# A change to a kernel

A Trainium2 kernel in raw Bass. Each change is traced through the code before it is run; then its result is given, and at the end why.

## The reference

~~~python
import numpy as np
import jax
import jax.numpy as jnp
def _softmax(x, axis=-1):
    return jax.nn.softmax(x, axis=axis)
def _gelu(x):
    return jax.nn.gelu(x, approximate=True)
def _silu(x):
    return jax.nn.silu(x)
def _sigmoid(x):
    return jax.nn.sigmoid(x)
def _layernorm(x, axis=-1, eps=1e-05):
    m = jnp.mean(x, axis=axis, keepdims=True)
    v = jnp.var(x, axis=axis, keepdims=True)
    return (x - m) / jnp.sqrt(v + eps)
def _scatter_add(tgt, idx, src, axis=0):
    return tgt.at[idx].add(src)
def _segment_sum(src, seg, n):
    return jax.ops.segment_sum(src, seg, n)
kernel_name = 'mk_adj_preln_d2_adj_r2_5b7474'
def setup_inputs(seed: int=0):
    np.random.seed(seed)
    _w = jnp.asarray
    def _rec_inputs():
        import jax
        import jax.numpy as jnp
        _gk = jax.random.key(seed)
        x = -0.000929 + 1 * jax.random.normal(jax.random.fold_in(_gk, 1), (4096, 128), jnp.float32)
        _w = (1.0 + jnp.arange(4096, dtype=jnp.float32)) ** (-0.5)
        _w = _w / _w.mean()
        _pij = jnp.clip(0.000976562 * _w[:, None] * _w[None, :], 0.0, 1.0)
        _a = jax.random.uniform(jax.random.fold_in(_gk, 2), (4096, 4096)) < _pij
        adj = _a.astype(jnp.int32)
        return (x, adj)
    x, adj = _rec_inputs()
    def _L0_gnn_setup():
        import jax, jax.numpy as jnp
        import numpy as np
        NEG_INF = -9000000000000000.0
        ALPHA = 0.2
        key = jax.random.key(seed)
        k1, k2, k3, k4 = jax.random.split(key, 4)
        N, F_IN, H, D = (4096, 128, 4, 32)
        h = jax.random.normal(k1, (N, F_IN), dtype=jnp.float32)
        adj = jax.random.randint(k2, (N, N), 0, 2, dtype=jnp.int32)
        W = jax.random.normal(k3, (F_IN, H * D), dtype=jnp.float32) * (1.0 / np.sqrt(F_IN))
        a = jax.random.normal(k4, (1, H, 2 * D), dtype=jnp.float32)
        return {'h': h, 'adj': adj, 'W': W, 'a': a}
    _L0_gnn_all = _L0_gnn_setup()
    _L0_gnn_in = {k: v for k, v in _L0_gnn_all.items() if k in ('W', 'a')}
    del _L0_gnn_all
    def _L1_gnn_setup():
        import jax, jax.numpy as jnp
        import numpy as np
        from jax import lax
        N = 4096
        D = 128
        CHUNK = 128
        key = jax.random.key(seed)
        k1, k2 = jax.random.split(key)
        x = jax.random.normal(k1, (N, D), dtype=jnp.float32)
        adj = jax.random.randint(k2, (N, N), 0, 2, dtype=jnp.int32)
        return {'x': x, 'adj': adj}
    _L1_gnn_all = _L1_gnn_setup()
    _L1_gnn_in = {k: v for k, v in _L1_gnn_all.items() if k in ()}
    del _L1_gnn_all
    return {'x': x, 'adj': adj, 'L0_gnn_W': _L0_gnn_in['W'], 'L0_gnn_a': _L0_gnn_in['a']}
def reference(x, adj, L0_gnn_W, L0_gnn_a):
    import jax
    import jax.numpy as jnp
    def _L0_gnn_ref(h, adj, W, a):
        import jax, jax.numpy as jnp
        import numpy as np
        NEG_INF = -9000000000000000.0
        ALPHA = 0.2
        N = h.shape[0]
        H = a.shape[1]
        D = a.shape[2] // 2
        Wh = (h @ W).reshape(N, H, D)
        a_src = a[0, :, :D]
        a_dst = a[0, :, D:]
        s_src = jnp.einsum('nhd,hd->nh', Wh, a_src)
        s_dst = jnp.einsum('nhd,hd->nh', Wh, a_dst)
        e = s_src[:, None, :] + s_dst[None, :, :]
        e = jnp.where(e >= 0, e, ALPHA * e)
        e = jnp.where(adj[:, :, None] > 0, e, NEG_INF)
        attention = jax.nn.softmax(e, axis=1)
        h_prime = jnp.einsum('ijh,jhd->ihd', attention, Wh)
        return jax.nn.elu(h_prime.reshape(N, H * D))
    def _L1_gnn_ref(x, adj):
        import jax, jax.numpy as jnp
        import numpy as np
        from jax import lax
        N = 4096
        D = 128
        CHUNK = 128
        n, d = x.shape
        neg = jnp.finfo(x.dtype).min
        adj_chunks = adj.reshape(n // CHUNK, CHUNK, n)
        def step(carry, a):
            mask = a != 0
            masked = jnp.where(mask[:, :, None], x[None, :, :], neg)
            m = jnp.max(masked, axis=1)
            has_nbr = jnp.any(mask, axis=1)
            out = jnp.where(has_nbr[:, None], m, jnp.zeros((), x.dtype))
            return (carry, out)
        _, out = lax.scan(step, None, adj_chunks)
        return out.reshape(n, d)
    h = jnp.maximum(_layernorm(x, axis=-1), 0.0)
    x = x + _L0_gnn_ref(h, adj, L0_gnn_W, L0_gnn_a)
    h = jnp.maximum(_layernorm(x, axis=-1), 0.0)
    x = x + _L1_gnn_ref(h, adj)
    return x
_drawn_inputs = setup_inputs
def setup_inputs(seed=0):
    import zlib
    import numpy as np
    out = dict(_drawn_inputs(seed))
    spreads = {}
    factors = {}
    for name, (base, spread) in spreads.items():
        noise = np.random.default_rng([zlib.crc32(name.encode()), seed]).standard_normal(out[name].shape)
        drawn = base * np.exp(spread * noise) if base else spread * noise
        out[name] = jnp.asarray(drawn.astype(out[name].dtype))
    for name, factor in factors.items():
        out[name] = (out[name] * factor).astype(out[name].dtype)
    return out
~~~

## The kernel

This version passes the check below. Parts that the changes do not touch are left out, as marked.

~~~python
from contextlib import ExitStack
import concourse.bass as bass
from concourse import mybir
F32 = mybir.dt.float32
I32 = mybir.dt.int32
I16 = mybir.dt.int16
BF16 = mybir.dt.bfloat16
F16 = mybir.dt.float16
ALU = mybir.AluOpType
ACT = mybir.ActivationFunctionType
AX = mybir.AxisListType.X
P = 128
ALPHA = 0.2
NEG_INF = -9000000000000000.0
EPS = 1e-05
class Chain:
    def __init__(self, eng, sem, base=0):
        self.eng, self.sem, self.base, self.n = eng, sem, base, 0
    def step(self, ins):
        self.n += 1
        ins.then_inc(self.sem, 1)
        self.eng.wait_ge(self.sem, self.base + self.n)
def general_path(nc, x, adj, W, a, out):
    N, D = x.shape
    H = a.shape[1]
    HD = a.shape[2] // 2
    T = N // P
    TG = 4
    NGRP = T // TG
    WX = D + 2 * H
    x_v = x.rearrange("(t p) d -> p t d", p=P)
    out_v = out.rearrange("(t p) d -> p t d", p=P)
    with ExitStack() as top:
        def sb(name, shape, dt=F32):
            return top.enter_context(nc.sbuf_tensor(name, shape, dt))
        ps = top.enter_context(nc.psum_tensor("ps", [P, 8, 512], F32))
        ident = sb("ident", [P, P])
        wx = sb("wx", [P, WX])
# ... lines 39 to 57 left out
        def layernorm(tag, load_x):
            with ExitStack() as ctx:
                def sem(name):
                    return ctx.enter_context(nc.semaphore(f"{tag}_{name}"))
# ... lines 62 to 68 left out
                def _(sp):
                    if load_x:
                        sp.dma_start(wx[:, 0:D], W).then_inc(w_in, 16)
                        sp.dma_start(abc[:, :], a.rearrange("o h k -> o (h k)").broadcast_to([P, 2 * D])).then_inc(w_in, 16)
                        sp.dma_start(xs[:, :, :], x_v).then_inc(x_in, 16)
                @block.gpsimd
                def _(pool):
                    if load_x:
                        nc.gpsimd.memset(ident[:, :], 0.0).then_inc(id0, 1)
                        pool.wait_ge(id0, 1)
                        nc.gpsimd.affine_select(out=ident[:, :], in_=ident[:, :], compare_op=ALU.not_equal, fill=1.0,
                                                base=0, pattern=[[-1, P]], channel_multiplier=1).then_inc(id1, 1)
                G = 8
                NC_ = T // G
# ... lines 83 to 134 left out
                def _(pe):
# ... lines 136 to 153 left out
                    if load_x:
                        for h in range(H):
                            for c in range(N // 512):
# ... lines 157 to 159 left out
                                nc.tensor.matmul(ps[:, 6 + c % 2, :], wab[:, h, :], hT[:, c * 512:(c + 1) * 512],
                                                 start=True, stop=True).then_inc(mm_done, 1)
        def dense_attention():
            with ExitStack() as ctx:
                def sem(name):
                    return ctx.enter_context(nc.semaphore(f"g0_{name}"))
# ... lines 166 to 169 left out
                C = T // 4
                STEPS = 2 + H * 6 + 4
                @block.sync
                def _(sp):
                    with sp.Fori(0, T) as t:
                        sp.wait_ge(tile_done, t + 1)
                        sp.dma_start(adjt[:, :], adj[bass.ds(t * P, P), :]).then_inc(adj_in, 16)
                @block.vector
                def _(dve):
                    nc.vector.memset(hp[:, :], 0.0).then_inc(tile_done, 1)
                    dve.wait_ge(tile_done, 1)
                    with dve.Fori(0, T) as t:
# ... lines 182 to 185 left out
                        for h in range(H):
# ... lines 187 to 190 left out
                            ch.step(nc.vector.tensor_tensor(u[:, :], u[:, :], negm[:, :], ALU.add))
                            nc.vector.tensor_reduce(nmax[:, h:h + 1], u[:, :], AX, ALU.max, negate=True).then_inc(e_ready, 1)
                            dve.wait_ge(p_ready, t * H + h + 1)
                            ch.step(nc.vector.reciprocal(rinv[:, h:h + 1], rsum[:, h:h + 1]))
                            dve.wait_ge(acc_done, t * H + h + 1)
                            ch.step(nc.vector.tensor_scalar(hp[:, h * HD:(h + 1) * HD], ps[:, 4, 0:HD], rinv[:, h:h + 1], None, ALU.mult))
                        xt = xs[:, bass.ds(t, 1), :].rearrange("p o d -> p (o d)")
                        nc.vector.tensor_scalar(u[:, 0:D], hp[:, :], 0.0, None, ALU.min).then_inc(elu_in, 1)
                        dve.wait_ge(elu_out, t + 1)
                        ch.step(nc.vector.scalar_tensor_tensor(out=u[:, 0:D], in0=hp[:, :], scalar=0.0, in1=u[:, D:2 * D], op0=ALU.max, op1=ALU.add))
                        ch.step(nc.vector.tensor_scalar(u[:, 0:D], u[:, 0:D], -1.0, None, ALU.add))
                        ch.step(nc.vector.tensor_scalar(hp[:, :], xt, 1.0, None, ALU.mult))
                        ch.step(nc.vector.tensor_tensor(hp[:, :], hp[:, :], u[:, 0:D], ALU.add))
                        nc.vector.tensor_scalar(xt, hp[:, :], 1.0, None, ALU.mult).then_inc(tile_done, 1)
                        dve.wait_ge(tile_done, t + 2)
                @block.scalar
                def _(act):
                    with act.Fori(0, T) as t:
                        for h in range(H):
                            act.wait_ge(e_ready, t * H + h + 1)
                            nc.scalar.activation(u[:, :], u[:, :], ACT.Exp, bias=nmax[:, h:h + 1],
                                                 accum_out=rsum[:, h:h + 1]).then_inc(p_ready, 1)
                            for c in range(C):
                                n = h * C + c
                                act.wait_ge(pT_done, t * (H * C) + n + 1)
                                nc.scalar.copy(pT[:, n % 2, :], ps[:, n % 2, :]).then_inc(pT_ready, 1)
                        act.wait_ge(elu_in, t + 1)
                        nc.scalar.activation(u[:, D:2 * D], u[:, 0:D], ACT.Exp).then_inc(elu_out, 1)
# ... lines 219 to 223 left out
                            def transposes(c):
                                n = h * C + c
                                for k in range(4):
                                    last = nc.tensor.transpose(ps[:, n % 2, k * P:(k + 1) * P],
                                                               u[:, (c * 4 + k) * P:(c * 4 + k + 1) * P], ident[:, :])
                                last.then_inc(pT_done, 1)
# ... lines 230 to 242 left out
        def dense_max():
            with ExitStack() as ctx:
                def sem(name):
                    return ctx.enter_context(nc.semaphore(f"g1_{name}"))
                NB = 4
# ... lines 248 to 252 left out
                def _(sp):
                    with sp.Fori(0, N // NB) as i:
                        for b in range(NB):
                            sp.wait_ge(copied, i * NB + NB)
                            sp.dma_start(tb[:, b, :].bitcast(I32), adj[bass.ds(i * NB + b, 1), :].broadcast_to([P, N])).then_inc(mask_in[b], 16)
                    sp.wait_ge(summed, T)
                    sp.dma_start(out_v, hn[:, :, :]).then_inc(out_done, 16)
                    sp.wait_ge(out_done, 16)
                @block.vector
                def _(dve):
                    nc.vector.memset(pooled[:, 0:NB], 0.0).then_inc(copied, NB)
                    dve.wait_ge(copied, NB)
                    with dve.Fori(0, N // NB) as i:
                        for b in range(NB):
                            dve.wait_ge(mask_in[b], i * 16 + 16)
                            nc.vector.memset(pooled[:, NB:NB + 1], 0.0)
                            nc.vector.tensor_tensor_reduce(out=u[:, :], in0=hT[:, :], in1=tb[:, b, :].bitcast(I32), scale=1.0, scalar=0.0,
                                                           op0=ALU.mult, op1=ALU.max, accum_out=pooled[:, b:b + 1]).then_inc(row_done, 1)
                            dve.wait_ge(row_done, i * NB + b + 1)
                        nc.vector.tensor_scalar(outT[:, bass.ds(i * NB, NB)], pooled[:, 0:NB], 1.0, None, ALU.mult).then_inc(copied, NB)
                        dve.wait_ge(copied, i * NB + 2 * NB)
                    for t in range(T):
# ... lines 275 to 277 left out
                def _(pe):
                    pe.wait_ge(copied, N + NB)
                    for t in range(T):
                        if t >= 4:
                            pe.wait_ge(summed, t - 3)
                        nc.tensor.transpose(ps[:, t % 4, 0:P], outT[:, t * P:(t + 1) * P], ident[:, :]).then_inc(tr_done, 1)
# ... lines 284 to 287 left out
def edge_batches(tiles):
    blocks = {1: 11, 2: 9, 3: 7, 4: 7, 5: 6, 6: 6}
    def unit(t):
        b = blocks.get(t, 5 if t < 11 else 4 if t < 21 else 3)
        return (t, 0, 1, 24 if t < 4 else 16, 8 if t < 4 else 4, b)
    hubs = [(0, r, 8, 32, 4, 3) for r in range(8)]
    cuts = [1, 2, 4, 7, 11, 16, 21, 27, tiles]
    return [hubs[0:4], hubs[4:8]] + [[unit(t) for t in range(a, b)] for a, b in zip(cuts, cuts[1:])]
BITS = 8
BIG = 1e30
# ... lines 298 to 302 left out
        self.unit0, self.size, self.at, self.block0, self.free_after = [], [], [], [], []
# ... lines 304 to 331 left out
    def whole(self, k):
        return [] if k == 0 or not 0 <= k < self.nb else [0, 1] if k == 1 else [k]
    def tiles(self, k):
        return sorted({u[0] for j in self.whole(k) for u in self.batches[j]})
def edge_path(nc, x, adj, W, a, out, top, missed):
    N, D = x.shape
    H = a.shape[1]
    HD = a.shape[2] // 2
    T = N // P
    WX = D + 2 * H
    C = N // BITS
    plan = Plan(T)
    RING = plan.ring
    NV, NB, NBT = plan.n, plan.blocks, plan.nb
    MAXB = max(g[5] for g in plan.groups)
    MW = 7
    NA = 4
    wh_table = nc.dram_tensor("wh_table", [N, WX], F32).ap()
    h1_table = nc.dram_tensor("h1_table", [N, D], F32).ap()
# ... lines 351 to 354 left out
    def sb(name, shape, dt=F32):
        return top.enter_context(nc.sbuf_tensor(name, shape, dt))
    ps = top.enter_context(nc.psum_tensor("psf", [P, 8, 512], F32))
    ident = sb("identf", [P, P])
    identb = sb("identb", [P, P], BF16)
    iota = sb("iota", [P, MAXB * P], I16)
    xs = sb("xsf", [P, T, D])
    idx = sb("idx", [P, NB], I32)
    meta = sb("meta", [P, NB, 3])
    kq = sb("kq", [P, NB])
    rowq = sb("rowq", [P, NB])
    last_q = sb("last_q", [P, NB])
    keep = sb("keep", [P, NB])
    def edge_attention():
      with ExitStack() as ctx:
        def sbl(name, shape, dt=F32):
            return ctx.enter_context(nc.sbuf_tensor(name, shape, dt))
        def sem(name):
            return ctx.enter_context(nc.semaphore(name))
        U = max(len(b) for b in plan.batches)
        XW = max(len(b) * (b[0][3] + MW) for b in plan.batches)
        SK = max(sum(u[5] for u in b) * b[0][3] for b in plan.batches)
        UK = max(len(b) * b[0][3] for b in plan.batches)
        SIZE = max(plan.size)
        adjt = sbl("adjf", [P, NA, N // 2], I32)
        adjb = sbl("adjb", [P, 2, N], BF16)
        Rm = sbl("Rm", [P, RING, P], BF16)
        OQ = sbl("OQ", [P, RING, P])
        G = sbl("G", [P, RING, WX])
        ge = sbl("ge", [P, 2, MAXB * P], BF16)
        hn = G[:, 0:T, 0:D]
        whsum = G[:, 40:44, 0:D]
        hTb = OQ[:, 0:8, :]
        whx = OQ[:, 28:28 + -(-T * WX // P), :].rearrange("p a b -> p (a b)")[:, 0:T * WX].rearrange("p (t w) -> p t w", w=WX)
        tri = sbl("tri", [P, P])
        packw = sbl("packw", [P, BITS, P], BF16)
# ... lines 391 to 396 left out
        X = sbl("X", [P, 2, XW])
        Xb = sbl("Xb", [P, 3, XW], BF16)
        s_all = sbl("s_all", [P, T, H])
        wd = sbl("wd", [P, 2, U, 64])
        wi = sbl("wi", [P, UK], I32)
        cand = sbl("cand", [P, UK * BITS], I32)
        valid = sbl("valid", [P, 3, UK])
        endr = sbl("endr", [P, U])
        eq = sbl("eq", [P, 2, SK], BF16)
        sq = sbl("sq", [P, RING, H])
        jq = sbl("jq", [P, 5, SIZE])
        e = sbl("e", [P, RING, H])
        dq = sbl("dq", [P, RING, H])
        E2 = sbl("E2", [P, SK * H])
# ... lines 411 to 425 left out
        mwh = sbl("mwh", [P, D])
        stats = sbl("stats", [P, T, 6])
        agg = sbl("agg", [P, T, 2])
        veps = sbl("veps", [P, T])
        rstd = sbl("rstd", [P, T])
        half = sbl("half", [P, T])
        wx = sbl("wxf", [P, WX])
        abc = OQ[:, 24:26, :].rearrange("p a b -> p (a b)")
        wa = OQ[:, 26:28, :].rearrange("p a b -> p (a b)").rearrange("p (h s d) -> p h s d", h=H, s=2)
        w_in, x_in = sem("w_in"), [sem(f"x_in{c}") for c in range(4)]
        adj_in = [sem(f"adj_in{b}") for b in range(NA)]
        adj_bf, packed, words_used = sem("adj_bf"), sem("packed"), sem("words_used")
        consts, pchain, chain = sem("consts"), sem("pchain"), sem("chain")
# ... lines 439 to 454 left out
            oq_n.append(oq_n[-1] + -(-plan.size[k] // 8))
        gat_need, tot = [], [0, 0]
        for k in range(NBT):
            tot[k % 2] += 16 * plan.size[k]
            gat_need.append(tot[k % 2])
        POINTS = 4
        NCONST = 1 + BITS + 6 + 1
        def taken(k, j):
            if k < 0:
                return len(plan.batches[0])
            if k + 1 >= NBT:
                return plan.n
            return plan.unit0[k + 1] + len(plan.batches[k + 1]) * (j + 1) // POINTS
        def words_free(k, j):
            n = taken(k, j)
            return min(max([t for t in range(T) if plan.last[t] < n], default=-1) + 2, T - 1)
        @block.sync
        def _(sp):
            sp.dma_start(wx[:, 0:D], W).then_inc(w_in, 16)
            sp.dma_start(abc[:, :], a.rearrange("o h k -> o (h k)").broadcast_to([P, 2 * D])).then_inc(w_in, 16)
            for c in range(4):
                g = slice(c * T // 4, (c + 1) * T // 4)
                sp.dma_start(xs[:, g, :], x_v[:, g, :]).then_inc(x_in[c], 16)
            def load_adj(m):
                if m >= NA:
                    sp.wait_ge(adj_bf, m - NA + 1)
                t, c = m // 2, (m % 2) * (N // 2)
                sp.dma_start(adjt[:, m % NA, :], adj[t * P:(t + 1) * P, c:c + N // 2]).then_inc(adj_in[m % NA], 16)
# ... lines 483 to 487 left out
        def _(pool):
            ch = Chain(pool, pchain)
            ch.step(nc.gpsimd.memset(ident[:, :], 0.0))
            nc.gpsimd.affine_select(out=ident[:, :], in_=ident[:, :], compare_op=ALU.not_equal, fill=1.0,
                                    base=0, pattern=[[-1, P]], channel_multiplier=1).then_inc(ident_ready, 1)
            nc.gpsimd.memset(half[:, :], -0.5).then_inc(consts, 1)
            for k in range(BITS):
                nc.gpsimd.memset(maskk[:, k:k + 1], (1 << (9 + k)) + C - 1).then_inc(consts, 1)
            nc.gpsimd.iota(cnum[:, :], pattern=[[1, C]], base=0, channel_multiplier=0,
                           allow_small_or_imprecise_dtypes=True).then_inc(consts, 1)
            nc.gpsimd.memset(ones_b[:, :], 1.0).then_inc(consts, 1)
            nc.gpsimd.iota(qpos[:, :], pattern=[[P, MAXB]], base=0, channel_multiplier=1,
                           allow_small_or_imprecise_dtypes=True).then_inc(consts, 1)
            nc.gpsimd.iota(iota[:, :], pattern=[[1, MAXB * P]], base=0, channel_multiplier=0,
                           allow_small_or_imprecise_dtypes=True).then_inc(consts, 1)
            nc.gpsimd.iota(rown[:, :], pattern=[[0, 1]], base=1, channel_multiplier=1,
                           allow_small_or_imprecise_dtypes=True).then_inc(consts, 1)
            nc.gpsimd.memset(avg[:, :], 1.0 / N).then_inc(consts, 1)
            ch.step(nc.gpsimd.memset(tri[:, :], 1.0))
            nc.gpsimd.affine_select(out=tri[:, :], in_=tri[:, :], compare_op=ALU.is_gt, fill=0.0,
                                    base=0, pattern=[[1, P]], channel_multiplier=-1).then_inc(consts, 1)
            pool.wait_ge(consts, NCONST)
            for c in range(4):
                g = slice(c * T // 4, (c + 1) * T // 4)
                pool.wait_ge(var0_ready, c + 1)
                nc.gpsimd.tensor_tensor(rstd[:, g], veps[:, g], half[:, g], ALU.pow).then_inc(rstd0_ready, 1)
            for g in range(1, T // 4):
                pool.wait_ge(whx_ready, 4 * g + 4)
# ... lines 516 to 519 left out
            for k in range(NBT + 4):
# ... lines 521 to 530 left out
                if tl:
                    pool.wait_ge(var1_ready, tl[-1] + 1)
                    g = slice(tl[0], tl[-1] + 1)
                    nc.gpsimd.tensor_tensor(rstd[:, g], veps[:, g], half[:, g], ALU.pow).then_inc(rstd1_ready, 1)
        @block.scalar
        def _(act):
            def convert(t):
                if t >= T:
                    return
                for m in (2 * t, 2 * t + 1):
                    act.wait_ge(adj_in[m % NA], 16 * (m // NA + 1))
                    if m % 2 == 0 and t >= 2:
                        act.wait_ge(packed, t - 1)
                    c = (m % 2) * (N // 2)
                    nc.scalar.activation(adjb[:, t % 2, c:c + N // 2], adjt[:, m % NA, :], ACT.Copy,
                                         accum_out=rc[:, t, m % 2:m % 2 + 1]).then_inc(adj_bf, 1)
            def wh_out(g):
                act.wait_ge(mm0_done, g + 1)
                if g % 2 == 0:
                    act.wait_ge(rstd0_ready, g // 2 + 1)
                for k in range(4):
                    t = 4 * g + k
                    w = ps[:, 2 + 2 * (g % 2) + k // 2, (k % 2) * WX:(k % 2 + 1) * WX]
                    nc.scalar.activation(whx[:, t, :], w, ACT.Copy, scale=rstd[:, t:t + 1]).then_inc(whx_ready, 1)
            def store_wh(g):
                act.wait_ge(whx_ready, 4 * g + 4)
                act.dma_start(wh_v[:, 4 * g:4 * g + 4, :], whx[:, 4 * g:4 * g + 4, :]).then_inc(wh_stored, 16)
# ... lines 558 to 573 left out
            def convert_to(last):
                nonlocal converted
                while converted < min(last, T - 1):
                    converted += 1
                    convert(converted)
            convert_to(words_free(-1, POINTS - 1) + 2)
            for k in range(NBT + 3):
# ... lines 581 to 588 left out
                for j in plan.whole(k - 2):
                    act.wait_ge(d_ready, j + 1)
                    bl = slice(plan.at[j], plan.at[j] + plan.size[j])
                    nc.scalar.activation(G[:, bl, D:D + H], dq[:, bl, :], ACT.Exp).then_inc(p_ready, 1)
                convert_to(words_free(k, 1) + 2)
                f = k - 3
# ... lines 595 to 619 left out
        def _(pe):
            pe.wait_ge(consts, NCONST)
            def pack(t):
                if t >= T:
                    return
                pe.wait_ge(adj_bf, 2 * t + 2)
                if t >= 2:
                    pe.wait_ge(words_used, plan.last[t - 2] + 1)
                o = ps[:, t % 2, :]
                for k in range(BITS):
                    nc.tensor.matmul(o, packw[:, k, :], adjb[:, t % 2, k * C:(k + 1) * C], start=(k == 0), stop=False)
                nc.tensor.matmul(o, ones_b[:, :], cnum[:, :], start=False, stop=True).then_inc(packed, 1)
            def means():
                pe.wait_ge(summed, T // 4 - 1)
                for k in range(4):
                    last = nc.tensor.matmul(ps[:, 7, 0:D], avg[:, :], whsum[:, k, :], start=(k == 0), stop=(k == 3))
                last.then_inc(mean_done, 1)
            pe.wait_ge(ident_ready, 1)
            pe.wait_ge(wx_ready, 2)
            for g in range(T // 4 + 1):
# ... lines 640 to 656 left out
                if g == 3:
                    pe.wait_ge(consts, NCONST)
                    pe.wait_ge(packw_ready, BITS + 1)
                if g in (3, 6):
                    pack(g // 3 - 1)
# ... lines 662 to 664 left out
            def pack_to(last):
                nonlocal packs
                while packs < last:
                    packs += 1
                    pack(packs)
            for k in range(NBT + 2):
                K = plan.batches[min(k, NBT - 1)][0][3]
                if k < NBT:
                    pe.wait_ge(x_ready, k + 1)
                    nu = len(plan.batches[k])
                    Xk = X[:, k % 2, 0:nu * (K + MW)].rearrange("p (u w) -> p u w", u=nu)
                    nc.tensor.matmul(ps[:, 2, 512 - nu:512], tri[:, :], Xk[:, :, K + 1], start=True, stop=True).then_inc(off_done, 1)
                pack_to(words_free(k, 0))
                if plan.whole(k - 2):
# ... lines 679 to 734 left out
        def _(dve):
            ch = Chain(dve, chain)
            step = ch.step
            V = nc.vector
            def mark(ins):
                ch.n += 1
                ins.then_inc(chain, 1)
                return ch.n
            def need(n):
                dve.wait_ge(chain, n)
            def spread(ap, n, k):
                return ap.rearrange("p (b o) -> p b o", o=1).broadcast_to([P, n, k])
            dve.wait_ge(ident_ready, 1)
            for k in range(BITS):
                V.tensor_scalar(packw[:, k, :], ident[:, :], float(1 << (9 + k)), None, ALU.mult).then_inc(packw_ready, 1)
            V.tensor_copy(identb[:, :], ident[:, :]).then_inc(packw_ready, 1)
            dve.wait_ge(w_in, 32)
# ... lines 752 to 754 left out
            need(n)
            V.tensor_reduce(wx[:, D:D + H], wa[:, :, 1, :], AX, ALU.add).then_inc(wx_ready, 1)
            V.tensor_reduce(wx[:, D + H:D + 2 * H], wa[:, :, 0, :], AX, ALU.add).then_inc(wx_ready, 1)
            for c in range(4):
                dve.wait_ge(x_in[c], 16)
# ... lines 760 to 766 left out
                g = slice(ts[0], ts[-1] + 1)
                V.tensor_scalar(veps[:, g], agg[:, g, 1], EPS, None, ALU.add).then_inc(var0_ready, 1)
                for t in ts:
                    last = V.tensor_scalar(hn[:, t, :], xs[:, t, :], agg[:, t, 0:1], 0.0, ALU.subtract, ALU.max)
                last.then_inc(c0_ready, 1)
            dve.wait_ge(consts, NCONST)
            words_at = {}
            def take_words(k, j):
                for v in range(0 if k < 0 else taken(k, j - 1), taken(k, j)):
                    t, r, F, _, GR, _ = plan.units[v]
                    b = plan.batch_of_unit[v]
                    u = v - plan.unit0[b]
                    dve.wait_ge(packed, t + 1)
                    words = ps[:, t % 2, :].rearrange("p (m g f) -> p f g m", g=GR, f=F)
                    for g in range(GR):
                        last = V.max(wd[:, b % 2, u, g * 8:g * 8 + 8], words[:, r, g, :])
                        if g < GR - 1:
                            words_at[b] = mark(last)
                    last.then_inc(words_used, 1)
            def extract(k):
# ... lines 787 to 823 left out
                mark(V.tensor_copy(Xk[:, :, K + 2], rown[:, :].broadcast_to([P, nu])))
                V.tensor_reduce(Xk[:, :, K + 1], vk, AX, ALU.add).then_inc(x_ready, 1)
            def rows_of_edges(k):
                batch = plan.batches[k]
                nu, K = len(batch), batch[0][3]
                W_ = nu * (K + MW)
                Xk = X[:, k % 2, 0:W_].rearrange("p (u w) -> p u w", u=nu)
                t0 = batch[0][0]
                s_k = s_all[:, t0:t0 + 1, :].broadcast_to([P, nu, H]) if batch[0][2] > 1 else s_all[:, t0:t0 + nu, :]
                if k == 0:
                    dve.wait_ge(s_copied, 1)
                mark(V.tensor_copy(Xk[:, :, K + 3:K + 7], s_k))
                dve.wait_ge(off_done, k + 1)
                mark(V.tensor_copy(Xk[:, :, K], ps[:, 2, 512 - nu:512]))
                step(V.tensor_tensor(endr[:, 0:nu], ps[:, 2, 512 - nu:512], Xk[:, :, K + 1], ALU.add))
                if plan.free_after[k] >= 0:
                    dve.wait_ge(agg_done, plan.tiles(plan.free_after[k])[-1] + 1)
                Xf = X[:, k % 2, 0:W_]
                parts = [lambda: V.tensor_copy(Xb[:, 0, 0:W_], Xf),
                         lambda: V.tensor_tensor(Xr[:, 0:W_], Xf, Xb[:, 0, 0:W_], ALU.subtract),
                         lambda: V.tensor_copy(Xb[:, 1, 0:W_], Xr[:, 0:W_]),
# ... lines 845 to 851 left out
                for p0 in range(0, nu, 2):
                    pair = range(p0, min(p0 + 2, nu))
                    for u in pair:
                        B = batch[u][5]
                        if p0:
                            need(used[u - 2])
                        made[u] = mark(V.tensor_scalar(ge[:, u % 2, 0:B * P], iota[:, 0:B * P], endr[:, u:u + 1], None, ALU.is_ge))
                    for u in pair:
                        B = batch[u][5]
                        at = plan.at[k] + plan.off[k][u]
                        need(made[u])
                        ins = V.scalar_tensor_tensor(out=Rm[:, at:at + B, :].rearrange("p b q -> p (b q)"), in0=iota[:, 0:B * P],
                                                     scalar=Xk[:, u, K:K + 1], in1=ge[:, u % 2, 0:B * P],
                                                     op0=ALU.is_ge, op1=ALU.subtract)
                        if u < nu - 1:
                            used[u] = mark(ins)
                ins.then_inc(r_ready, 1)
            def edges(k):
                batch = plan.batches[k]
                nu, K, S = len(batch), batch[0][3], plan.size[k]
                bl = slice(plan.block0[k], plan.block0[k] + S)
                at = slice(plan.at[k], plan.at[k] + S)
                dve.wait_ge(sel_done, k + 1)
                sel = ps[:, 2, 0:S * (K + MW)].rearrange("p (b w) -> p b w", b=S)
                n = mark(V.tensor_copy(meta[:, bl, :], sel[:, :, K:K + 3]))
                mark(V.tensor_copy(sq[:, at, :], sel[:, :, K + 3:K + 7]))
                need(n)
                mark(V.tensor_scalar(rowq[:, bl], meta[:, bl, 2], -1.0, None, ALU.add))
                for u, unit in enumerate(batch):
                    ub = slice(plan.block0[k] + plan.off[k][u], plan.block0[k] + plan.off[k][u] + unit[5])
                    n = mark(V.tensor_tensor(kq[:, ub], qpos[:, 0:unit[5]], meta[:, ub, 0], ALU.subtract))
                need(n)
                eqk = eq[:, k % 2, 0:S * K].rearrange("p (b k) -> p b k", b=S)
                pr = prod[:, 0:S * K].rearrange("p (b k) -> p b k", b=S)
                step(V.tensor_tensor(eqk, iota[:, 0:K].rearrange("p (o k) -> p o k", o=1).broadcast_to([P, S, K]),
                                     spread(kq[:, bl], S, K), ALU.is_equal))
                step(V.tensor_tensor(pr, eqk, sel[:, :, 0:K], ALU.mult))
                step(V.tensor_reduce(jq[:, 0, 0:S], pr, AX, ALU.add))
                n = mark(V.tensor_copy(jq[:, 1, 0:S].bitcast(I32), jq[:, 0, 0:S]))
                m = mark(V.tensor_scalar(jq[:, 2, 0:S].bitcast(I32), jq[:, 0, 0:S].bitcast(I32), 23, None, ALU.logical_shift_right))
                need(n)
                step(V.tensor_scalar(jq[:, 3, 0:S].bitcast(I32), jq[:, 1, 0:S].bitcast(I32), C - 1, None, ALU.bitwise_and))
                step(V.scalar_tensor_tensor(out=jq[:, 4, 0:S], in0=jq[:, 2, 0:S].bitcast(I32), scalar=float(C),
                                            in1=jq[:, 3, 0:S].bitcast(I32), op0=ALU.mult, op1=ALU.add))
                V.tensor_scalar(idx[:, bl], jq[:, 4, 0:S], -float((127 + 9) * C), 0.0, ALU.add, ALU.max).then_inc(idx_ready, 1)
            def scores(k):
                K, S = plan.batches[k][0][3], plan.size[k]
                at = slice(plan.at[k], plan.at[k] + S)
                dve.wait_ge(gathered[k % 2], gat_need[k])
                step(V.tensor_tensor(e[:, at, :], sq[:, at, :], G[:, at, D:D + H], ALU.add))
                step(V.scalar_tensor_tensor(out=e[:, at, :], in0=e[:, at, :], scalar=ALPHA, in1=e[:, at, :], op0=ALU.mult, op1=ALU.max))
                eqk = eq[:, k % 2, 0:S * K].rearrange("p (b k o) -> p b k o", b=S, o=1).broadcast_to([P, S, K, H])
                ek = e[:, at, :].rearrange("p b (o h) -> p b o h", o=1).broadcast_to([P, S, K, H])
                V.tensor_tensor(E2[:, 0:S * K * H].rearrange("p (b k h) -> p b k h", b=S, k=K), eqk, ek, ALU.mult
                                ).then_inc(e2_ready, 1)
            def maxima(k):
# ... lines 908 to 924 left out
                step(V.tensor_copy(m_[:, :, 1, :], mm))
                V.tensor_tensor(m_[:, :, 2, :], mm, m_[:, :, 1, :], ALU.subtract).then_inc(max_ready, 1)
            def less_max(k):
                dve.wait_ge(mback_done, k)
                n0 = 0
                for j in plan.whole(k):
                    S = plan.size[j]
                    at = slice(plan.at[j], plan.at[j] + S)
                    mb_ = ps[:, 4, n0 * 12:(n0 + S) * 12].rearrange("p (b a h) -> p b h a", b=S, a=3)
                    step(V.tensor_reduce(dq[:, at, :], mb_, AX, ALU.add))
                    step(V.tensor_tensor(dq[:, at, :], e[:, at, :], dq[:, at, :], ALU.subtract))
                    V.tensor_scalar(dq[:, at, :], dq[:, at, :], 0.0, None, ALU.min).then_inc(d_ready, 1)
                    n0 += S
            def weigh(k):
                for j in plan.whole(k):
                    dve.wait_ge(p_ready, j + 1)
                    for u, unit in enumerate(plan.batches[j]):
                        at = plan.at[j] + plan.off[j][u]
                        bl = slice(at, at + unit[5])
                        g = G[:, bl, 0:D].rearrange("p b (h d) -> p b h d", h=H)
                        last = V.tensor_tensor(g, g, G[:, bl, D:D + H].rearrange("p b (h o) -> p b h o", o=1).broadcast_to(
                            [P, unit[5], H, HD]), ALU.mult)
                        if k > 1 or (j == 1 and u == len(plan.batches[1]) - 1):
                            last.then_inc(g_ready, 1)
            def finish(k):
# ... lines 950 to 959 left out
                V.tensor_tensor(hp[:, 0:nt, :].rearrange("p t (h d) -> p t h d", h=H),
                                ag[:, 0:nt, 0:D].rearrange("p t (h d) -> p t h d", h=H),
                                den[:, 0:nt, :].rearrange("p t (h o) -> p t h o", o=1).broadcast_to([P, nt, H, HD]),
                                ALU.mult).then_inc(ag_used, 1)
                dve.wait_ge(ag_used, k)
                for j, t in enumerate(tl):
                    n = mark(V.scalar_tensor_tensor(out=hp[:, j, :], in0=mwh[:, :], scalar=none[:, t:t + 1], in1=hp[:, j, :],
                                                    op0=ALU.mult, op1=ALU.add))
                need(n)
                V.tensor_scalar(mn[:, 0:nt, :], hp[:, 0:nt, :], 0.0, None, ALU.min).then_inc(elu_in, 1)
            def finish_rest(k):
                tl = plan.tiles(k)
                nt = len(tl)
                g = slice(tl[0], tl[-1] + 1)
                dve.wait_ge(elu_out, k)
                flat = lambda ap: ap.rearrange("p t d -> p (t d)")
                step(V.scalar_tensor_tensor(out=flat(hp[:, 0:nt, :]), in0=flat(hp[:, 0:nt, :]), scalar=0.0, in1=flat(ex[:, 0:nt, :]),
                                            op0=ALU.max, op1=ALU.add))
                step(V.scalar_tensor_tensor(out=flat(xs[:, g, :]), in0=flat(hp[:, 0:nt, :]), scalar=-1.0, in1=flat(xs[:, g, :]),
                                            op0=ALU.add, op1=ALU.add))
                for t in tl:
                    n = mark(V.bn_stats(stats[:, t, :], xs[:, t, :]))
                need(n)
                for t in tl:
                    n = mark(V.bn_aggr(agg[:, t, :], stats[:, t, :]))
                need(n)
                V.tensor_scalar(veps[:, g], agg[:, g, 1], EPS, None, ALU.add).then_inc(var1_ready, nt)
                if k >= 3:
                    dve.wait_ge(h1_stored[k % 2], 16 * ((k - 1) // 2))
                for j, t in enumerate(tl):
                    last = V.tensor_scalar(h1b[:, k % 2, j, :], xs[:, t, :], agg[:, t, 0:1], 0.0, ALU.subtract, ALU.max)
                last.then_inc(c1_ready, 1)
# ... lines 992 to 1009 left out
                    weigh(k - 2)
                if 0 <= k - 1 < NBT:
                    scores(k - 1)
                take_words(k, 3)
                if plan.tiles(k - 3):
                    finish_rest(k - 3)
            step(V.tensor_scalar(last_q[:, :], rowq[:, :], 0.0, None, ALU.is_ge))
            step(V.tensor_reduce(missed[:, 0:1], last_q[:, :], AX, ALU.add))
            step(V.tensor_reduce(missed[:, 1:2], rc[:, :, :].rearrange("p t c -> p (t c)"), AX, ALU.add))
            step(V.tensor_tensor(missed[:, 2:3], missed[:, 1:2], missed[:, 0:1], ALU.subtract))
            step(V.tensor_scalar(keep[:, :], kq[:, :], 0.0, None, ALU.is_gt))
            step(V.tensor_scalar(last_q[:, :], meta[:, :, 1], -1.0, None, ALU.add))
            step(V.tensor_tensor(last_q[:, :], last_q[:, :], kq[:, :], ALU.is_equal))
    def edge_max():
      with ExitStack() as ctx:
        def sbl(name, shape, dt=F32):
            return ctx.enter_context(nc.sbuf_tensor(name, shape, dt))
        def sem(name):
            return ctx.enter_context(nc.semaphore(name))
        NG = 12
# ... lines 1030 to 1035 left out
        S = sbl("S", [P, 5, P])
        Sb = sbl("Sb", [P, 4, P])
        OL = sbl("OL", [P, 6, P])
# ... lines 1039 to 1046 left out
        LASTB = {plan.unit_block0[i] + plan.groups[i][5] - 1: i for i in range(NV)}
        FIRSTB = {plan.unit_block0[i]: i for i in range(NV)}
        @block.gpsimd
        def _(pool):
            for n in range(NB):
                if n >= NG:
                    pool.wait_ge(tr_done, n - NG + 1)
                pool.indirect_dma_start(G1[:, n % NG, :], None, h1_table,
                                        bass.IndirectOffsetOnAxis(ap=idx[:, n:n + 1], axis=0)).then_inc(found[n % NG], 16)
# ... lines 1056 to 1075 left out
        def _(pe):
            pe.wait_ge(ones_ready, 2)
            nc.tensor.matmul(ps[:, 6, 0:1], onesf[:, :], missed[:, 2:3], start=True, stop=True).then_inc(miss_done, 1)
            for n in range(NB + 5):
                if n < NB:
# ... lines 1081 to 1108 left out
        def _(dve):
            V = nc.vector
# ... lines 1111 to 1115 left out
            for n in range(NB + 7):
                if n < NB:
# ... lines 1118 to 1122 left out
                        dve.wait_ge(scan_done, n)
                    start = 0.0 if n in FIRSTB else S[:, (n - 1) % 5, P - 1:P]
                    V.tensor_tensor_scan(S[:, n % 5, :], Fl[:, n % 3, :], ps[:, 1 + n % 2, 0:P], start, ALU.mult, ALU.max
                                         ).then_inc(scan_done, 1)
                    if n >= 6:
                        dve.wait_ge(pool_done, n - 5)
                    V.tensor_scalar(OL[:, n % 6, :], iota[:, 0:P], rowq[:, n:n + 1], last_q[:, n:n + 1], ALU.is_equal, ALU.mult
                                    ).then_inc(ol_ready, 1)
                m = n - 6
                if m in LASTB:
                    i = LASTB[m]
                    t, r, F, K, GR, B = plan.groups[i]
                    dve.wait_ge(pool_done, m + 1)
# ... lines 1136 to 1150 left out
        def _(sp):
            for t in range(T):
                sp.wait_ge(pool_used, plan.last[t] + 1)
                sp.wait_ge(out_ready, t + 1)
                sp.dma_start(out_v[:, t, :], rows_out[:, t, :]).then_inc(stored, 16)
            sp.wait_ge(stored, 16 * T)
    edge_attention()
    edge_max()
def gnn_kernel(nc, x, adj, W, a, out):
    with ExitStack() as kept:
        missed = kept.enter_context(nc.sbuf_tensor("missed", [P, 4], F32))
        with ExitStack() as top:
            edge_path(nc, x, adj, W, a, out, top, missed)
        gap = nc.values_load(missed[0:1, 3:4].bitcast(I32), min_val=0, max_val=1 << 24)
        with nc.If(gap > 0):
            general_path(nc, x, adj, W, a, out)
_INS = ['x', 'adj', 'L0_gnn_W', 'L0_gnn_a']
_OUTS = [((4096, 128), 'float32')]
def kernel(**inputs):
# ... lines 1170 to 1175 left out
    for name in _INS:
        a = _np.ascontiguousarray(inputs[name])
        arrays[f"in_{name}_dram"] = a
        args.append(nc.dram_tensor(f"in_{name}_dram", a.shape, _mybir.dt.from_np(a.dtype), kind="ExternalInput").ap())
    for i, (shape, dtype) in enumerate(_OUTS):
        dt = _mybir.dt.from_np(_np.dtype(dtype))
        args.append(nc.dram_tensor(f"out_{i}_dram", shape, dt, kind="ExternalOutput").ap())
# ... lines 1183 to 1187 left out
~~~

## The check

Each version is built for the chip and then run in the instruction-level simulator with its race detector on. The run must end, and the outputs must be finite and agree with the reference within bounds. A version can fail by a data race, a semaphore race, a deadlock, NaN or inf, wrong values, a read of memory that it has not written, or a refusal by the build. The simulator fills memory that was never written with NaN and refuses most reads of bytes that still belong to an earlier tile.

## Change 1, to the kernel above

~~~diff
--- before.py
+++ after.py
@@ -362,7 +362,6 @@
     idx = sb("idx", [P, NB], I32)
     meta = sb("meta", [P, NB, 3])
     kq = sb("kq", [P, NB])
-    rowq = sb("rowq", [P, NB])
     last_q = sb("last_q", [P, NB])
     keep = sb("keep", [P, NB])
     def edge_attention():
@@ -381,7 +380,8 @@
         Rm = sbl("Rm", [P, RING, P], BF16)
         OQ = sbl("OQ", [P, RING, P])
         G = sbl("G", [P, RING, WX])
-        ge = sbl("ge", [P, 2, MAXB * P], BF16)
+        near = sbl("near", [P, 2, MAXB * P], I16)
+        slots = sbl("slots", [P, 32], I16)
         hn = G[:, 0:T, 0:D]
         whsum = G[:, 40:44, 0:D]
         hTb = OQ[:, 0:8, :]
@@ -401,7 +401,8 @@
         wi = sbl("wi", [P, UK], I32)
         cand = sbl("cand", [P, UK * BITS], I32)
         valid = sbl("valid", [P, 3, UK])
-        endr = sbl("endr", [P, U])
+        some = sbl("some", [P, U])
+        ends = sbl("ends", [P, 2, U])
         eq = sbl("eq", [P, 2, SK], BF16)
         sq = sbl("sq", [P, RING, H])
         jq = sbl("jq", [P, 5, SIZE])
@@ -429,7 +430,7 @@
         veps = sbl("veps", [P, T])
         rstd = sbl("rstd", [P, T])
         half = sbl("half", [P, T])
-        wx = sbl("wxf", [P, WX])
+        wx = OQ[:, 62:64, :].rearrange("p a b -> p (a b)")[:, 0:WX]
         abc = OQ[:, 24:26, :].rearrange("p a b -> p (a b)")
         wa = OQ[:, 26:28, :].rearrange("p a b -> p (a b)").rearrange("p (h s d) -> p h s d", h=H, s=2)
         w_in, x_in = sem("w_in"), [sem(f"x_in{c}") for c in range(4)]
@@ -458,7 +459,7 @@
             tot[k % 2] += 16 * plan.size[k]
             gat_need.append(tot[k % 2])
         POINTS = 4
-        NCONST = 1 + BITS + 6 + 1
+        NCONST = 1 + BITS + 7 + 1
         def taken(k, j):
             if k < 0:
                 return len(plan.batches[0])
@@ -498,7 +499,9 @@
             nc.gpsimd.memset(ones_b[:, :], 1.0).then_inc(consts, 1)
             nc.gpsimd.iota(qpos[:, :], pattern=[[P, MAXB]], base=0, channel_multiplier=1,
                            allow_small_or_imprecise_dtypes=True).then_inc(consts, 1)
-            nc.gpsimd.iota(iota[:, :], pattern=[[1, MAXB * P]], base=0, channel_multiplier=0,
+            nc.gpsimd.iota(iota[:, :], pattern=[[1, MAXB * P]], base=1, channel_multiplier=0,
+                           allow_small_or_imprecise_dtypes=True).then_inc(consts, 1)
+            nc.gpsimd.iota(slots[:, :], pattern=[[1, 32]], base=0, channel_multiplier=0,
                            allow_small_or_imprecise_dtypes=True).then_inc(consts, 1)
             nc.gpsimd.iota(rown[:, :], pattern=[[0, 1]], base=1, channel_multiplier=1,
                            allow_small_or_imprecise_dtypes=True).then_inc(consts, 1)
@@ -835,7 +838,13 @@
                 mark(V.tensor_copy(Xk[:, :, K + 3:K + 7], s_k))
                 dve.wait_ge(off_done, k + 1)
                 mark(V.tensor_copy(Xk[:, :, K], ps[:, 2, 512 - nu:512]))
-                step(V.tensor_tensor(endr[:, 0:nu], ps[:, 2, 512 - nu:512], Xk[:, :, K + 1], ALU.add))
+                n = mark(V.tensor_scalar(some[:, 0:nu], Xk[:, :, K + 1], 1.0, None, ALU.min))
+                mark(V.tensor_tensor(ends[:, 1, 0:nu], ps[:, 2, 512 - nu:512], Xk[:, :, K + 1], ALU.add))
+                need(n)
+                mark(V.scalar_tensor_tensor(out=ends[:, 0, 0:nu], in0=ps[:, 2, 512 - nu:512], scalar=1.0, in1=some[:, 0:nu],
+                                            op0=ALU.add, op1=ALU.mult))
+                need(n + 1)
+                step(V.tensor_tensor(ends[:, 1, 0:nu], ends[:, 1, 0:nu], some[:, 0:nu], ALU.mult))
                 if plan.free_after[k] >= 0:
                     dve.wait_ge(agg_done, plan.tiles(plan.free_after[k])[-1] + 1)
                 Xf = X[:, k % 2, 0:W_]
@@ -855,14 +864,14 @@
                         B = batch[u][5]
                         if p0:
                             need(used[u - 2])
-                        made[u] = mark(V.tensor_scalar(ge[:, u % 2, 0:B * P], iota[:, 0:B * P], endr[:, u:u + 1], None, ALU.is_ge))
+                        made[u] = mark(V.tensor_scalar(near[:, u % 2, 0:B * P], iota[:, 0:B * P], ends[:, 0, u:u + 1], ends[:, 1, u:u + 1],
+                                                        ALU.max, ALU.min))
                     for u in pair:
                         B = batch[u][5]
                         at = plan.at[k] + plan.off[k][u]
                         need(made[u])
-                        ins = V.scalar_tensor_tensor(out=Rm[:, at:at + B, :].rearrange("p b q -> p (b q)"), in0=iota[:, 0:B * P],
-                                                     scalar=Xk[:, u, K:K + 1], in1=ge[:, u % 2, 0:B * P],
-                                                     op0=ALU.is_ge, op1=ALU.subtract)
+                        ins = V.tensor_tensor(Rm[:, at:at + B, :].rearrange("p b q -> p (b q)"), near[:, u % 2, 0:B * P],
+                                              iota[:, 0:B * P], ALU.is_equal)
                         if u < nu - 1:
                             used[u] = mark(ins)
                 ins.then_inc(r_ready, 1)
@@ -876,14 +885,13 @@
                 n = mark(V.tensor_copy(meta[:, bl, :], sel[:, :, K:K + 3]))
                 mark(V.tensor_copy(sq[:, at, :], sel[:, :, K + 3:K + 7]))
                 need(n)
-                mark(V.tensor_scalar(rowq[:, bl], meta[:, bl, 2], -1.0, None, ALU.add))
                 for u, unit in enumerate(batch):
                     ub = slice(plan.block0[k] + plan.off[k][u], plan.block0[k] + plan.off[k][u] + unit[5])
                     n = mark(V.tensor_tensor(kq[:, ub], qpos[:, 0:unit[5]], meta[:, ub, 0], ALU.subtract))
                 need(n)
                 eqk = eq[:, k % 2, 0:S * K].rearrange("p (b k) -> p b k", b=S)
                 pr = prod[:, 0:S * K].rearrange("p (b k) -> p b k", b=S)
-                step(V.tensor_tensor(eqk, iota[:, 0:K].rearrange("p (o k) -> p o k", o=1).broadcast_to([P, S, K]),
+                step(V.tensor_tensor(eqk, slots[:, 0:K].rearrange("p (o k) -> p o k", o=1).broadcast_to([P, S, K]),
                                      spread(kq[:, bl], S, K), ALU.is_equal))
                 step(V.tensor_tensor(pr, eqk, sel[:, :, 0:K], ALU.mult))
                 step(V.tensor_reduce(jq[:, 0, 0:S], pr, AX, ALU.add))
@@ -1013,7 +1021,7 @@
                 take_words(k, 3)
                 if plan.tiles(k - 3):
                     finish_rest(k - 3)
-            step(V.tensor_scalar(last_q[:, :], rowq[:, :], 0.0, None, ALU.is_ge))
+            step(V.tensor_scalar(last_q[:, :], meta[:, :, 2], 0.0, None, ALU.is_gt))
             step(V.tensor_reduce(missed[:, 0:1], last_q[:, :], AX, ALU.add))
             step(V.tensor_reduce(missed[:, 1:2], rc[:, :, :].rearrange("p t c -> p (t c)"), AX, ALU.add))
             step(V.tensor_tensor(missed[:, 2:3], missed[:, 1:2], missed[:, 0:1], ALU.subtract))
@@ -1126,7 +1134,7 @@
                                          ).then_inc(scan_done, 1)
                     if n >= 6:
                         dve.wait_ge(pool_done, n - 5)
-                    V.tensor_scalar(OL[:, n % 6, :], iota[:, 0:P], rowq[:, n:n + 1], last_q[:, n:n + 1], ALU.is_equal, ALU.mult
+                    V.tensor_scalar(OL[:, n % 6, :], iota[:, 0:P], meta[:, n, 2:3], last_q[:, n:n + 1], ALU.is_equal, ALU.mult
                                     ).then_inc(ol_ready, 1)
                 m = n - 6
                 if m in LASTB:
~~~

### Trace

1. The diff, hunk by hunk.
 - `rowq` [P, NB] is removed.
 - `ge` (BF16) becomes `near` (I16, same shape), and `slots` [P, 32] I16 is added.
 - `endr` [P, U] becomes `some` [P, U] plus `ends` [P, 2, U].
 - `wx` becomes a view of `OQ[:, 62:64]`, first WX columns.
 - `NCONST` goes from 16 to 17.
 - `iota` gets base 1, and a new iota fills `slots`.
 - `rows_of_edges` builds both interval bounds, multiplied by `some`, and tests equality after a clamp.
 - `edges` drops `rowq` and compares `slots` with `kq`.
 - `last_q` reads `meta[:, :, 2]` with `is_gt`.
 - `OL` compares `iota` with `meta[:, n, 2:3]`.

2. Space. The batches have 12, 12, 11, 16, 19, 20, 20, 20, 18 and 15 blocks, so NB = 163. Removing `rowq` frees 652 bytes per partition and `wx` frees 544. U = 6, so `some` and `ends` add 48 bytes over `endr`, and `slots` adds 64. `near` has the width of `ge`. Usage falls.

3. Does the new `wx` overlap `whx`? T*WX = 32*136 = 4352 = 34*128, so `whx` fills blocks 28 to 61 exactly. `wx` takes 136 of the 256 floats in blocks 62 and 63. `abc` is 24:26, `wa` is 26:28 and `hTb` is 0:8. No printed view overlaps. The view needs RING >= 64. `plan.ring` is computed in left-out lines (`__init__`), and so are some view definitions; nothing is guessed about them. Printed lines need at least 62. Keeping four batches of 19 to 20 blocks live would need nearly 80, but that depth is not shown.

4. Is `wx` written before it is read? `sp.dma_start(wx[:, 0:D], W)` increments `w_in`, and the vector queue passes `dve.wait_ge(w_in, 32)`, which is the full count of both loads. The two reduces fill columns 128 to 135, and PE waits `wx_ready` at 2. All 136 columns have writers under the new name.

5. Can ring data overwrite `wx` too early? In a linear ring the first batches would start at 0, 12, 24, 35 and 51, so blocks 62 and 63 would first belong to batch 4. Its OQ data comes from its `Rm`, which PE must process after its prologue, where `wx` is read. The Trainium skill says matmuls complete in program order, so a signal from that later PE work covers the prologue reads. The lines that copy into OQ are left out. `whx`, next door, additionally lives until `wh_stored`, and `whx` itself needs `mm0_done` from the matmuls that read `wx`. `wx` is therefore dead before `whx` is, and batch 2 already overwrites `whx`.

6. Constants count: half 1, masks 8, `cnum`, `ones_b`, `qpos`, `iota`, `slots`, `rown` and `avg` 7, `tri` 1. The total is 17, and `1 + BITS + 7 + 1` is 17. The vector queue has `dve.wait_ge(consts, NCONST)` before words and edges, so both tables are ready before use.

7. Interval logic. With start s and count c > 0, `some` = 1, the bounds are s+1 and s+c, and `iota` at column i holds i+1. `near` = min(max(i+1, s+1), s+c) equals i+1 exactly for s <= i < s+c. The old mask was (i >= s) - (i >= s+c), the same set. Example s = 3, c = 2: columns 3 and 4 give 4 and 5, both equal; column 2 gives 4 against 3; column 5 gives 5 against 6.
 With c = 0: would s+1 and s leave a false match? Both bounds are multiplied by 0, `near` = 0, and `iota` is at least 1, so the row is empty, as before.

8. Range of I16. `iota` reaches 11*128 = 1408. The bounds reach at most 32*128 = 4096 for hubs and 24*128 = 3072 otherwise. All are exact in fp32 and fit int16; the BF16 output holds only 0 or 1.

9. Ordering of the new vector operations. The same-engine hazard is real: the Trainium skill (VectorE page) says DRAIN does not make a read-after-write safe. Let `some` be mark n, the `ends[:, 1]` addition n+1, and the `ends[:, 0]` operation n+2. `need(n)` precedes the read of `some`. `need(n + 1)` precedes the in-place product. The final `step` is n+3 and waits for everything, so `ends[:, 0]` is also complete before `near` is built. For batch 0 and batch 9 the count is relative, so nothing shifts.
 Is `Xk[:, :, K + 1]` visible when `some` reads it? Its reduce increments `x_ready`, not `chain`. PE waits `x_ready` k+1 before producing `off_done`, and the vector queue waits `off_done` k+1 first. The chain holds.

10. Reuse of the buffers. Within a batch, u = 2 overwrites `near` slot 0 after `need(used[0])`, which marks the Rm operation that read it; u = 3 does the same with slot 1. The last Rm operation is unmarked but increments `r_ready`; `edges(k)` waits `sel_done`, which depends on the selection matmuls using that Rm, before the next batch. The ordering of those calls lies partly in left-out lines, and the printed waits are those of `ge`. `ends` readers are covered by `need(made[u])`, and `some` readers by the `step`.

11. Operand legality. The two scalars of the clamp are both F32 [P, 1], satisfying the same-dtype rule. The bound operations have one PSUM tensor input, with the second in SBUF; `scalar=1.0` is immediate. `near == iota` takes two int16 SBUF inputs on partition 0. PSUM bank 2 reads finish before `r_ready`, ahead of the selection matmuls.

12. `edges`: `need(n)` names the copy into `meta`, so `kq` sees it, and the later `need(n)` takes the last `kq` mark. `slots` is 0-based and K <= 32, so `eq` keeps its meaning. In its table, hub K = 32 uses the whole width.

13. Row numbers. `rown` is 1..128, so `meta[..., 2]` is row+1, or 0 on empty positions. `meta > 0` equals the old `rowq >= 0`. `OL` compares i+1 with row+1; an empty position's 0 never matches. `meta` is allocated in `edge_path`, so it survives into `edge_max`, and its writes were waited long before. Any other use of `rowq` or 0-based `iota` would be in left-out lines; the printed uses are all converted.

14. Weighing. No printed line yields a fault. The riskiest new access is `wx` inside OQ blocks 62 and 63. It is closed by the exact end of `whx` at 62 and the `wx_ready`, `mm0_done`, `whx_ready` dependencies, leaving RING and the hidden aliases as residual doubt. The forecast is that the version passes.

Verdict before the run: it passes the check (chance of passing: 83 in 100).

### Result

The version passed the check.

## Why change 1 passed

A near version gave wrong values:

~~~text
output 0 (4096, 128): relative error 5.671e-01 (under 2e-2 is asked for); farthest at (1497, 91): -0.8099784851074219 for 3.4737792015075684
~~~

From that version to this one:

~~~diff
--- before.py
+++ after.py
@@ -363,5 +363,4 @@
     meta = sb("meta", [P, NB, 3])
     kq = sb("kq", [P, NB])
-    rowq = sb("rowq", [P, NB])
     last_q = sb("last_q", [P, NB])
     keep = sb("keep", [P, NB])
@@ -887,5 +886,4 @@
                 mark(V.tensor_copy(sq[:, at, :], sel[:, :, K + 3:K + 7]))
                 need(n)
-                mark(V.tensor_scalar(rowq[:, bl], meta[:, bl, 2], -1.0, None, ALU.add))
                 for u, unit in enumerate(batch):
                     ub = slice(plan.block0[k] + plan.off[k][u], plan.block0[k] + plan.off[k][u] + unit[5])
@@ -1024,5 +1022,5 @@
                 if plan.tiles(k - 3):
                     finish_rest(k - 3)
-            step(V.tensor_scalar(last_q[:, :], rowq[:, :], 0.0, None, ALU.is_ge))
+            step(V.tensor_scalar(last_q[:, :], meta[:, :, 2], 0.0, None, ALU.is_gt))
             step(V.tensor_reduce(missed[:, 0:1], last_q[:, :], AX, ALU.add))
             step(V.tensor_reduce(missed[:, 1:2], rc[:, :, :].rearrange("p t c -> p (t c)"), AX, ALU.add))
@@ -1137,5 +1135,5 @@
                     if n >= 6:
                         dve.wait_ge(pool_done, n - 5)
-                    V.tensor_scalar(OL[:, n % 6, :], iota[:, 0:P], rowq[:, n:n + 1], last_q[:, n:n + 1], ALU.is_equal, ALU.mult
+                    V.tensor_scalar(OL[:, n % 6, :], iota[:, 0:P], meta[:, n, 2:3], last_q[:, n:n + 1], ALU.is_equal, ALU.mult
                                     ).then_inc(ol_ready, 1)
                 m = n - 6
~~~

The change gives `iota` base 1 so that an emptied interval, with both `ends` multiplied by `some` to 0, matches no column. Every other reader of `iota` must then move too. `edges` gets the 0-based `slots`. The selector `OL` now compares `iota[:, 0:P]` with `meta[:, n, 2:3]`. That column comes from `rown`, which is 1 to 128 by `base=1`, so row r meets column r, and an empty position's 0 meets none.

The near version kept `mark(V.tensor_scalar(rowq[:, bl], meta[:, bl, 2], -1.0, None, ALU.add))` and compared `rowq[:, n:n + 1]` with the 1-based `iota`. There i + 1 == r puts row r in column r - 1; row 0 matches nothing and column 127 is never set. Its `rowq >= 0` count equals the new `meta > 0` count, so that edit sends nothing to the fallback. The maxima likely land one row off, which fits a finite but large error: -0.81 for 3.47, relative error 5.671e-01. The deciding rule comes from the code: both sides of `is_equal` must count from the same base.

The trace in hindsight. Step 13 decided it: "`OL` compares i+1 with row+1". Recounted: 163 blocks; 17 constants; `whx` ends at block 62 (28 + 34); 11*128 = 1408; marks n to n+3. Step 14 ranks the `wx` view above the base shift, although the near run failed on the base shift. Steps 3, 5, 10 and 13 lean on left-out lines: ring size, the OQ copies, call order and other uses of `iota`. The pass settles, for the simulator, that blocks 62 and 63 exist, that no race was found there, and that no unseen 0-based use gives wrong values. A run on a chip: not run.

To carry over. When a shared index table changes its base, list every reader of it and check by one worked index that the other side of each comparison has the same base, including readers in a later phase such as `edge_max`.
